# A change to a kernel

A Trainium2 kernel in raw Bass. Each change is traced through the code before it is run; then its result is given, and at the end why.

## The inputs

From the reference program:

~~~python
kernel_name = 'mk_xattn_ffn_d1_seqx_r8_d8a6bd'
~~~

The reference program's inputs, by name, type and shape:

~~~text
x: float32 [4, 512, 128]
ctx_1024: float32 [4, 154, 128]
mask_SxS2_ik0: int32 [512, 154]
L0_xattn_Wq: float32 [128, 128]
L0_xattn_bq: float32 [128]
L0_xattn_Wk: float32 [128, 128]
L0_xattn_bk: float32 [128]
L0_xattn_Wv: float32 [128, 128]
L0_xattn_bv: float32 [128]
L0_xattn_Wo: float32 [128, 128]
L0_xattn_bo: float32 [128]
L0_ffn_Wg: float32 [128, 16]
L0_ffn_W1: float32 [16, 128, 256]
L0_ffn_b1: float32 [16, 256]
L0_ffn_W11: float32 [16, 128, 256]
L0_ffn_b11: float32 [16, 256]
L0_ffn_W2: float32 [16, 256, 128]
L0_ffn_b2: float32 [16, 128]
L0_ffn_Ws1: float32 [128, 512]
L0_ffn_bs1: float32 [512]
L0_ffn_Ws11: float32 [128, 512]
L0_ffn_bs11: float32 [512]
L0_ffn_Ws2: float32 [512, 128]
L0_ffn_bs2: float32 [128]
~~~

## The kernel

This version passes the check below. Parts that the changes do not touch are left out, as marked.

~~~python
from contextlib import ExitStack
import concourse.bass as bass
from concourse import mybir
ALU = mybir.AluOpType
ACT = mybir.ActivationFunctionType
AX = mybir.AxisListType
F32 = mybir.dt.float32
F32R = mybir.dt.float32r
BF16 = mybir.dt.bfloat16
I32 = mybir.dt.int32
U32 = mybir.dt.uint32
P = 128
B, S, D = 4, 512, 128
NH, DK = 16, 8
SK = 154
SKP = 160
NG, HG = 4, 4
NE, H = 16, 256
NX = 18
NT = B * S // P
QT = S // P
TOK = B * S
EPS = 1e-5
MASKED = -float(2 ** 100)
BIG = 1e30
TILES = 2 * TOK // P + NE
# ... lines 27 to 29 left out
FILL = 8
XW = D + 2
NB = 3 * NE
C_ID = 0
C_MQ = 128
C_MK = 129
C_SELM = 130
C_SELO = 134
C_EPS = 138
C_DESC = 139
C_UP = 155
C_T128 = 283
C_TILE = C_T128 + NE
C_SPARE = C_TILE + TILES
C_DEST = C_SPARE + TILES
C_QUAD = C_DEST + 2 * NT
C_PART = C_QUAD + HG
C_WHO = C_PART + 3
C_ROW = C_WHO + 1
C_FIRST = C_ROW + 1
C_LAST = C_FIRST + 1
C_END = C_LAST + 32
V_BQ, V_BK, V_B1, V_B11 = 0, 4, 8, 12
V_END = 16
CW = SKP + P
# ... lines 55 to 62 left out
        self.eng, self.sem, self.base, self.i, self.per, self.k = eng, sem, 0, 0, 0, 0
# ... lines 64 to 72 left out
def reach(eng, sem, i, per, k):
    if isinstance(i, int) and i * per + k <= 0:
        return
    eng.wait_ge(sem, i * per + k)
# ... lines 77 to 82 left out
def build(nc, x, ctx_t, wq, wk, wv, wo, mask_q, mask_k, bias_cols, bv_rows, bo_rows, bs_rows, wg,
          b_rows, w_shared, w_up, w_down, consts, out):
    stack = ExitStack()
    with stack:
        def sb(name, shape, dt=F32):
            return stack.enter_context(nc.sbuf_tensor(name, shape, dt))
        def sem(name):
            return stack.enter_context(nc.semaphore(name))
        slot_dram = nc.dram_tensor("slot_rows", (SLOTS, XW), F32, kind="Internal").ap()
        result_dram = nc.dram_tensor("result_rows", (SLOTS + 2 * TOK, D), F32, kind="Internal").ap()
        cst = sb("cst", [P, C_END])
        vec = sb("vec", [P, V_END])
        xs = sb("xs", [P, NT, D])
        x_hi, x_lo = sb("x_hi", [P, TOK], F32R), sb("x_lo", [P, TOK], F32R)
        bn, mv = sb("bn", [P, NT, 6]), sb("mv", [P, NT, 2])
        std, rstd, nmr = sb("std", [P, NT]), sb("rstd", [P, NT]), sb("nmr", [P, NT])
        xr = [sb(f"xr{k}", [P, NT, XW]) for k in range(2)]
# ... lines 100 to 102 left out
        cum, nb, thr = (sb(n, [P, B + 1, NE]) for n in ("cum", "nb", "thr"))
        end, delta, q_new, q_jump = (sb(n, [P, B, NE]) for n in ("end", "delta", "q_new", "q_jump"))
        q_last, q_step = sb("q_last", [P, B + 1, NE]), sb("q_step", [P, NE])
        rank, piece = sb("rank", [P, QT, NE]), sb("piece", [P, QT, NE])
        scr, past = sb("scr", [P, NE, NE]), sb("past", [P, B, NE])
        te_part, te_one, te_col = sb("te_part", [P, B]), sb("te_one", [P, B + 1]), sb("te_col", [P, 1])
        slot_f, slot = sb("slot_f", [P, 2, NT]), sb("slot", [P, 2, NT], U32)
        on_t = sb("on_t", [P, S])
        xn_b = on_t[:, :].rearrange("p (q d) -> p q d", q=QT)
        zero = sb("zero", [P, FILL * XW])
        bsr = sb("bsr", [NB, D])
        wg_s, wg_hl = sb("wg_s", [P, NE]), sb("wg_hl", [P, 2 * NE], F32R)
        w_raw = sb("w_raw", [P, 2, WE])
        up_b, one_b = sb("up_b", [P, P], BF16), sb("one_b", [P, P], BF16)
        w = sb("w", [P, 2, 2, 2 * H], F32R)
        wd = sb("wd", [P, NE, 2 * D])
        wr = sb("wr", [P, NE, WU])
        b_raw = sb("b_raw", [NB, D])
        b_part, b_sel = (sb(n, [NB, D], BF16) for n in ("b_part", "b_sel"))
        b_all = sb("b_all", [P, D], BF16)
        attention = ExitStack()
# ... lines 124 to 129 stand in the diff
        wq_hi, wq_lo = sa("wq_hi", [P, NG * P], F32R), sa("wq_lo", [P, NG * P], F32R)
        wk_hi, wk_lo = sa("wk_hi", [P, NG * P], F32R), sa("wk_lo", [P, NG * P], F32R)
        wv_hi, wv_lo = sa("wv_hi", [P, D], F32R), sa("wv_lo", [P, D], F32R)
# ... lines 133 to 154 stand in the diff
        on = sa("on", [P, QT, D])
        attention.close()
# ... lines 157 to 163 left out
        yo = sb("yo", [P, 4, D])
        xo = sb("xo", [P, NT, 2, D])
# ... lines 166 to 172 stand in the diff
         xn_done, xt_done, xhi_done, xlo_done, ctx_hi_done, ctx_split, k_mm,
         k_part_done, k_stack_done, ks_done, ksl_done, v_mm, v_done, rinv_done, vx_done, vl_done, q_mm,
         q_part_done, qs_done, smax_mm, max_done, mt_mm, qmax_done, st_mm, exp_done, pv_mm, os_done, ot_mm,
# ... lines 176 to 182 stand in the diff
            "k_stack_done ks_done ksl_done v_mm v_done rinv_done vx_done vl_done q_mm q_part_done qs_done smax_mm "
# ... lines 184 to 190 stand in the diff
        ld_r = [sem(f"ld_r{c}") for c in range(B)]
        returned = [sem(f"returned{r}") for r in range(4)]
        ident = cst[:, C_ID:C_ID + P]
        def up_weights(n):
            e = block_of(n)
            return wr[:, e, :] if e < NE else wu[:, rung(n) % RW, :]
# ... lines 197 to 218 stand in the diff
            def load_rows(g):
                if g >= 2:
                    sp.wait_ge(tx_mm, g - 1)
                    sp.wait_ge(meta_done, g - 1)
                sp.dma_start(xg[:, g % 2, :, :], rows[GROUPS[g]]).then_inc(ld_g[g % 2], 16)
            ring = [n for n in range(RUN) if block_of(n) >= NE]
            def load_weights(d):
                n = block_of(ring[d])
                e = sp.value_load(te[0:1, n:n + 1], min_val=0, max_val=NE - 1)
                if d >= RW:
                    sp.wait_ge(eh_done, 2 * (ring[d - RW] + 1))
                sp.dma_start(wu[:, d % RW, :], w_up[bass.ds(e, 1), :, :].rearrange("a p n -> (a p) n")
                             ).then_inc(ld_u[d % RW], 16)
            sp.wait_ge(tile_known, 1)
            for d in range(RW):
                load_weights(d)
            sp.wait_ge(sent, 2 * NT * 16)
# ... lines 236 to 244 left out
            for r in range(4):
                sp.wait_ge(returned[r], (RUN - r + 3) // 4 * 16)
            pairs = result_dram[SLOTS:SLOTS + 2 * TOK, :].rearrange("(p t k) d -> p t k d", t=NT, k=2)
            for c in range(B):
                sp.dma_start(xo[:, QT * c:QT * c + QT, :, :], pairs[:, QT * c:QT * c + QT, :, :]).then_inc(ld_r[c], 16)
            for c in range(B):
                sp.wait_ge(out_done, c + 1)
                sp.dma_start(out[:, QT * c:QT * c + QT, :], xs[:, QT * c:QT * c + QT, :]).then_inc(stored, 16)
            sp.wait_ge(zeroed, 16)
            sp.wait_ge(stored, 16 * B)
        @block.vector
        def _(dve):
            chain = Chain(dve, dve_step)
            link = chain.then
            def statistics(tiles, rows):
# ... lines 260 to 278 stand in the diff
                return xs[:, bass.ds((b + nb) * QT + q, 1), :].rearrange("p a d -> p (a d)")
            def batch_statistics(b, nb):
                reach(dve, x1_done, b, 1, nb + 1)
                statistics(range(QT), (batch_rows(b, nb, q) for q in range(QT))).then_inc(ln_step, 1)
                reach(dve, ln_step, b, 3, 3 * nb + 1)
                for q in range(QT):
# ... lines 285 to 291 stand in the diff
                                         op0=ALU.mult, op1=ALU.mult).then_inc(ln_step, 1)
                reach(dve, ln_step, b, 3, 3 * nb + 3)
                reach(dve, turned_lo, b, 1, nb)
                reach(dve, copied, b, 1, nb)
                for q in range(QT):
                    last = dve.tensor_scalar(xn_b[:, q, :], batch_rows(b, nb, q), rstd[:, q:q + 1], nmr[:, q:q + 1],
                                             ALU.mult, ALU.add)
                last.then_inc(normed, 1)
            def batch_low(b, nb):
                reach(dve, turned_hi, b, 1, nb + 1)
                tok = bass.ds((b + nb) * S, S)
                dve.tensor_tensor(x_lo[:, tok], ps[:, T_, :], x_hi[:, tok].bitcast(F32), ALU.subtract).then_inc(turned_lo, 1)
# ... lines 304 to 308 left out
            def largest(b, of, m, one):
                tiles = slice(QT * b, QT * b + QT)
                link(dve.tensor_reduce(four(m, b), of[:, tiles, :], AX.X, ALU.max))
                link(dve.tensor_tensor(one[:, tiles, :], of[:, tiles, :], four_rows(m, b), ALU.is_equal))
            def first_of_largest(b, one):
                tiles = slice(QT * b, QT * b + QT)
# ... lines 315 to 317 left out
            def read_logits(b):
                tiles = slice(QT * b, QT * b + QT)
# ... lines 320 to 323 left out
            def pick(b, step):
                tiles = slice(QT * b, QT * b + QT)
# ... lines 326 to 339 left out
            def gates(b):
# ... lines 341 to 343 left out
                tiles = slice(QT * b, QT * b + QT)
# ... lines 345 to 348 left out
            def slots(b, step):
                tiles = slice(QT * b, QT * b + QT)
# ... lines 351 to 360 left out
                elif step == 2:
                    link(dve.tensor_tensor(delta[:, b, :], nb[:, b + 1, :], nb[:, b, :], ALU.subtract))
                    dve.tensor_tensor_scan(end[:, b, :], delta[:, b, :], zero[:, 0:NE],
                                           end[:, b - 1, NE - 1:NE] if b else float(NE), ALU.add, ALU.add).then_inc(scanned, 1)
# ... lines 365 to 374 left out
                else:
# ... lines 376 to 378 left out
                    dve.tensor_copy(slot[:, :, tiles], slot_f[:, :, tiles]).then_inc(slots_done, 1)
            def next_blocks(b):
                dve.tensor_scalar(thr[:, b + 1, :], nb[:, b + 1, :], float(P), None, ALU.mult)
                link(dve.scalar_tensor_tensor(out=q_step[:, :], in0=delta[:, b, :], scalar=0.0, in1=q_jump[:, b, :],
                                              op0=ALU.is_gt, op1=ALU.mult))
                link(dve.tensor_tensor(q_last[:, b + 1, :], q_last[:, b, :], q_step[:, :], ALU.add))
            def tile_experts():
                link(dve.tensor_scalar(past[:, :, :], end[:, :, :], cst[:, C_ROW:C_ROW + 1], None, ALU.is_le))
                link(dve.tensor_reduce(te_part[:, :], past[:, :, :], AX.X, ALU.add))
                link(dve.scalar_tensor_tensor(out=te_one[:, 0:B], in0=past[:, :, NE - 1], scalar=-float(NE), in1=te_part[:, :],
                                              op0=ALU.mult, op1=ALU.add))
# ... lines 390 to 442 stand in the diff
                                                in1=bor[:, :].unsqueeze(1).to_broadcast([P, B, D]),
                                                op0=ALU.add, op1=ALU.add)
            def key_stack(b, m):
                reach(dve, k_part_done, b, 4, m + 1)
                reach(dve, ks_done, b, 16, 4 * m - 4)
                dve.scalar_tensor_tensor(out=k_stack[:, m % 2, :], in0=ps[:, Q_, 0:SKP],
                                         scalar=vec[:, V_BK + m % 4:V_BK + m % 4 + 1], in1=k_part[:, m % 2, :].bitcast(F32),
                                         op0=ALU.add, op1=ALU.subtract).then_inc(k_stack_done, 1)
            def q_stack(b, m):
                reach(dve, q_part_done, b, 4, m + 1)
                reach(dve, st_mm, b, 20, 5 * m + 5 - 20)
                dve.scalar_tensor_tensor(out=qs[:, m % 4, :], in0=ps[:, Q_, :],
                                         scalar=vec[:, V_BQ + m % 4:V_BQ + m % 4 + 1], in1=q_part[:, m % 2, :].bitcast(F32),
                                         op0=ALU.add, op1=ALU.subtract).then_inc(qs_done, 1)
            def row_max(b, m, q):
                for a in range(2):
                    reach(dve, smax_mm, b, 32, 8 * m + 2 * q + a + 1)
                    dve.tensor_reduce(mpad[:, m % 2, q, 96 + 2 * a:98 + 2 * a],
                                      ps[:, KS_ + a, 0:2 * SK].rearrange("p (c k) -> p c k", c=2),
                                      AX.X, ALU.max, negate=True).then_inc(max_done, 1)
            def normalize(b, m):
# ... lines 464 to 467 left out
                dve.reciprocal(rinv[:, :, :], o[:, :, :, DK]).then_inc(rinv_done, 1)
# ... lines 469 to 472 left out
            def value_rows(b, nb):
# ... lines 474 to 476 left out
                dve.tensor_tensor(v_all[:, :, :], ps[:, M_, 0:2 * D].rearrange("p (a n) -> p a n", a=2),
                                  bvr[:, :].unsqueeze(1).to_broadcast([P, 2, D]), ALU.add).then_inc(v_done, 1)
            def add_attention(b, nb):
                reach(dve, x1_mm, b, 1, nb + 1)
                tiles = bass.ds((b + nb) * QT, QT)
                dve.tensor_tensor(xs[:, tiles, :], ps[:, T_, :].rearrange("p (q d) -> p q d", q=QT), xs[:, tiles, :],
                                  ALU.add).then_inc(x1_done, 1)
            def bias_step(k):
# ... lines 485 to 494 left out
                else:
                    ins = dve.tensor_tensor(b_raw[:, :], b_raw[:, :], b_part[:, :], ALU.subtract)
                ins.then_inc(b_step, 1)
            def batch(b):
                last = b == B - 1
                for g in range(NG):
# ... lines 501 to 508 stand in the diff
                        gates(b - 2)
                    if g == 1 and b >= 2:
# ... lines 511 to 514 left out
                        key_stack(b, g + 2)
                    if g == 3 and b:
# ... lines 517 to 522 stand in the diff
                        next_blocks(b - 2)
                    if g == 3 and b:
# ... lines 525 to 530 stand in the diff
                        add_attention(b, -1)
                        batch_statistics(b, -1)
# ... lines 533 to 549 left out
                    if b == 0 and g in (1, 2):
                        if g == 1:
                            dve.wait_ge(ld_b, 32)
# ... lines 553 to 575 stand in the diff
            def linear_half(k):
                u = k % 4
# ... lines 578 to 581 left out
                dve.scalar_tensor_tensor(out=f_h[:, k % RF, :], in0=ps[:, AB_ + 2 * (k % 2) + 1, :],
                                         scalar=vec[:, V_B11 + u:V_B11 + u + 1], in1=f_s[:, k % 2, :],
                                         op0=ALU.add, op1=ALU.mult).then_inc(h_done, 1)
            def add_shared(c):
                dve.wait_ge(w2_mm, 2 * c + 2)
                rows = xs[:, QT * c:QT * c + QT, :]
                dve.tensor_tensor(rows, ps[:, SUM_[c % 2], :].rearrange("p (q d) -> p q d", q=QT), rows,
                                  ALU.add).then_inc(x2_done, 1)
# ... lines 590 to 631 left out
            def meta(g):
                dve.wait_ge(ld_g[g % 2], 16 * (g // 2) + 16)
                cols = slice(4 * g, 4 * g + 4)
# ... lines 635 to 638 left out
            def hidden(n):
# ... lines 640 to 642 left out
                for c in range(2):
                    dve.wait_ge(esilu_done, 2 * n + c + 1)
                    cols = slice(P * c, P * c + P)
# ... lines 646 to 669 left out
        def _(pool):
# ... lines 671 to 684 left out
            def values(b, m):
                reach(pool, v_done, b, 1, m // 4 + 1)
                reach(pool, pv_mm, b, 20, 5 * m + 5 - 20)
                cols = slice(32 * (m % 4), 32 * (m % 4) + 32)
                pool.tensor_copy(vx[:, HG * (m % 4):HG * (m % 4) + HG, 0:DK],
                                 v_all[:, 0, cols].rearrange("p (h d) -> p h d", d=DK)).then_inc(vx_done, 1)
                pool.tensor_tensor(vl[:, m % 4, :, 0:DK],
                                   v_all[:, 1, cols].rearrange("p (j d) -> p j d", d=DK),
                                   cst[:, C_QUAD:C_QUAD + HG].unsqueeze(2).to_broadcast([P, HG, DK]),
                                   ALU.mult).then_inc(vl_done, 1)
            def split_weights(e):
                pool.wait_ge(ld_f[e], 16)
                pool.tensor_copy(w[:, e, 0, :], w_raw[:, e, 0:2 * H]).then_inc(w_split, 1)
                pool.wait_ge(w_split, 2 * e + 1)
                pool.tensor_tensor(w[:, e, 1, :], w_raw[:, e, 0:2 * H], w[:, e, 0, :].bitcast(F32), ALU.subtract).then_inc(w_split, 1)
            def send(c, pairs):
                pool.wait_ge(slots_done, c + 1)
                pool.wait_ge(copied, c + 1)
                for i in pairs:
                    t, k = QT * c + i // 2, i % 2
                    pool.indirect_dma_start(out=slot_dram[:, :],
                                            out_offset=bass.IndirectOffsetOnAxis(ap=slot[:, k, t:t + 1], axis=0),
                                            in_=xr[k][:, t, :], in_offset=None).then_inc(sent, 16)
            def batch(b):
                last = b == B - 1
                for g in range(NG):
                    if not last or g + 2 < NG:
                        key_stacks(b, g + 2)
                    if not last or g + 1 < NG:
                        values(b, g + 1)
                    if g == 1 and b < B - 1:
                        context_low(b + 1)
                    if g and b >= 2:
# ... lines 718 to 731 stand in the diff
            send(B - 1, range(2 * QT))
            for n in range(RUN):
                pool.wait_ge(yo_done, n + 1)
                pool.indirect_dma_start(out=result_dram[:, :],
                                        out_offset=bass.IndirectOffsetOnAxis(ap=dest[:, n:n + 1], axis=0),
# ... lines 737 to 747 stand in the diff
            def copy_rows(b, nb):
                for k in range(2):
                    last = act.activation(xr[k][:, bass.ds((b + nb) * QT, QT), 0:D], xn_b[:, :, :], ACT.Copy)
                last.then_inc(copied, 1)
            def gate_exp(b):
                act.wait_ge(ex_in, b + 1)
# ... lines 754 to 769 stand in the diff
                reach(act, k_stack_done, b, 4, m - 1)
                act.activation(k_part[:, m % 2, :], ps[:, Q_, 0:SKP], ACT.Identity, bias=mbk[:, m % 4:m % 4 + 1],
                               scale=cst[:, C_MK:C_MK + 1]).then_inc(k_part_done, 1)
            def q_hi(b, m):
                reach(act, q_mm, b, 4, m + 1)
                reach(act, qs_done, b, 4, m - 1)
                act.activation(q_part[:, m % 2, :], ps[:, Q_, :], ACT.Identity, bias=mbq[:, m % 4:m % 4 + 1],
                               scale=cst[:, C_MQ:C_MQ + 1]).then_inc(q_part_done, 1)
            def q_max_rows(b, m):
                reach(act, mt_mm, b, 4, m + 1)
                act.activation(qs[96:128, m % 4, :], ps[96:128, M_, :], ACT.Copy).then_inc(qmax_done, 1)
            def exponent(b, g, t):
# ... lines 782 to 784 left out
                act.activation(pf[:, n % RP, :], ps[:, ST_ + n % 2, :], ACT.Exp, scale=DK ** -0.5).then_inc(exp_done, 1)
            def context_high(b, nb):
                reach(act, k_mm, b, 4, 4 * nb)
                reach(act, v_mm, b, 1, nb)
                act.activation(c_hi[:, :], ctx_s[:, bass.ds(b + nb, 1), :].rearrange("p a n -> p (a n)"),
                               ACT.Copy).then_inc(ctx_hi_done, 1)
            def outputs(b, g):
                reach(act, pv_mm, b, 20, 5 * g + 5)
                reach(act, ot_mm, b, 4, g)
                act.activation(o_s[:, :], ps[:, O_, :], ACT.Copy).then_inc(os_done, 1)
            def turned_outputs(b, nb):
                reach(act, ont_mm, b, 1, nb + 1)
                reach(act, x1_mm, b, 1, nb)
                act.activation(on_t[:, :], ps[:, T_, :], ACT.Copy).then_inc(ont_done, 1)
            def batch(b):
                last = b == B - 1
                for g in range(NG):
# ... lines 802 to 809 left out
                        outputs(b, g - 1)
                    if g == 1 and b:
# ... lines 812 to 818 stand in the diff
                    if next2:
                        q_hi(b, g + 2)
# ... lines 821 to 826 stand in the diff
                        copy_rows(b, -1)
# ... lines 828 to 838 stand in the diff
            for b in range(B):
                batch(b)
            def silu(k):
# ... lines 842 to 844 left out
                act.activation(f_s[:, k % 2, :], ps[:, AB_ + 2 * (k % 2), :], ACT.Silu,
                               bias=vec[:, V_B1 + u:V_B1 + u + 1]).then_inc(silu_done, 1)
# ... lines 847 to 862 left out
            def x_group(g):
                act.wait_ge(tx_mm, g + 1)
                if g >= 2:
                    act.wait_ge(lin_mm, 4 * (g - 1))
                act.activation(x_t[:, g % 2, :], ps[:, TX_ + g % 2, :], ACT.Copy).then_inc(xgt_done, 1)
            def silu_tile(n):
                act.wait_ge(gate_mm, n + 1)
                for c in range(2):
                    if n >= 2:
                        act.wait_ge(eh_done, 2 * (n - 2) + c + 1)
                    cols = slice(P * c, P * c + P)
                    act.activation(e_s[:, n % 2, cols], ps[:, A_ + n % 2, cols], ACT.Silu,
                                   bias=up_weights(n)[:, 2 * H + c:2 * H + c + 1]).then_inc(esilu_done, 1)
# ... lines 876 to 881 left out
        def _(pe):
            def split_mm(out_ap, w_hi_ap, w_lo_ap, m_hi_ap, m_lo_ap, start=True, stop=True):
                pe.matmul(out_ap, w_hi_ap, m_hi_ap, start=start, stop=False)
                pe.matmul(out_ap, w_hi_ap, m_lo_ap, start=False, stop=False)
# ... lines 886 to 896 stand in the diff
                w = slice(P * (m % 4), P * (m % 4) + P)
# ... lines 898 to 903 stand in the diff
            def values(b, nb):
                reach(pe, qmax_done, b, 4, 4 * nb)
                reach(pe, lg_done, b, 1, nb - 1)
                for a, w in enumerate((slice(0, P), slice(SKP, SKP + P))):
                    last = split_mm(ps[:, M_, D * a:D * a + D], c_hi[:, w], c_lo[:, w], wv_hi[:, :], wv_lo[:, :])
# ... lines 909 to 930 left out
            def scores(b, m, t):
# ... lines 932 to 941 left out
                pe.matmul(o, lhs, qs[:, g, :], start=t == 0, stop=True).then_inc(st_mm, 1)
# ... lines 943 to 956 left out
            def turn_out(b, m):
                reach(pe, os_done, b, 4, m + 1)
                reach(pe, on_done, b, 4, m)
                if m % 4 == 0:
# ... lines 961 to 966 stand in the diff
            def turn_normed(b, nb):
                reach(pe, normed, b, 1, nb + 1)
                if nb:
                    reach(pe, on_done, b, 4, 1)
                for q in range(QT):
                    last = pe.transpose(ps[:, T_, P * q:P * q + P], xn_b[:, q, :], ident)
# ... lines 973 to 1009 left out
            def batch(b):
                last = b == B - 1
                for g in range(NG):
                    next1, next2 = not last or g + 1 < NG, not last or g + 2 < NG
                    scores(b, g, 2)
                    if next2:
                        keys(b, g + 2)
# ... lines 1017 to 1020 left out
                    if g == 3 and not last:
# ... lines 1022 to 1027 stand in the diff
                    if g == 1 and b:
                        project(b, -1)
# ... lines 1030 to 1047 left out
                        weighted(b, g, t)
                    if next2:
# ... lines 1050 to 1071 stand in the diff
            for b in range(B):
                batch(b)
            def first(k):
                reach(pe, silu_done, 0, 0, k - 1)
                reach(pe, h_done, 0, 0, k - 1)
                e, u, tok = k % 4 // 2, k % 2, slice(k // 4 * S, k // 4 * S + S)
                for m, done in ((0, a_mm), (1, b_mm)):
                    cols = slice(H * m + P * u, H * m + P * u + P)
                    split_mm(ps[:, AB_ + 2 * (k % 2) + m, :], w[:, e, 0, cols], w[:, e, 1, cols], x_hi[:, tok],
                             x_lo[:, tok]).then_inc(done, 1)
# ... lines 1082 to 1135 left out
            def up(n):
                g = n // 4
                weights, d = up_weights(n), rung(n)
# ... lines 1139 to 1210 left out
def kernel(x, ctx_1024, mask_SxS2_ik0, L0_xattn_Wq, L0_xattn_bq, L0_xattn_Wk, L0_xattn_bk, L0_xattn_Wv, L0_xattn_bv,
# ... lines 1212 to 1222 left out
    ctx_t = np.zeros((D, B, CW), np.float32)
# ... lines 1224 to 1233 left out
    arrays = {
# ... lines 1235 to 1243 left out
        "bv_rows": np.tile(np.asarray(L0_xattn_bv), (P, 1)),
        "bo_rows": np.tile(np.asarray(L0_xattn_bo), (P, 1)),
# ... lines 1246 to 1261 left out
~~~

## The check

Each version is built for the chip and then run in the instruction-level simulator with its race detector on. The run must end, and the outputs must be finite and agree with the reference within bounds. A version can fail by a data race, a semaphore race, a deadlock, NaN or inf, wrong values, a read of memory that it has not written, or a refusal by the build. The simulator fills memory that was never written with NaN and refuses most reads of bytes that still belong to an earlier tile.

## Change 1, to the kernel above

~~~diff
--- before.py
+++ after.py
@@ -124,6 +124,7 @@
         def sa(name, shape, dt=F32):
             return attention.enter_context(nc.sbuf_tensor(name, shape, dt))
         bor, row_nan = sa("bor", [P, D]), sa("row_nan", [P, QT])
+        row_any, row_inv = sa("row_any", [P, QT]), sa("row_inv", [P, QT])
         wo_s, bvr, ctx_s = sa("wo_s", [P, D]), sa("bvr", [P, D]), sa("ctx_s", [P, B, CW])
         identb = sa("identb", [P, P], BF16)
         mq_b, mk_b = sa("mq_b", [P, QT, SK], BF16), sa("mk_b", [P, S], BF16)
@@ -133,22 +134,17 @@
         mbq, mbk = sa("mbq", [P, NG]), sa("mbk", [P, NG])
         mpad = sa("mpad", [P, 2, QT, P])
         vx, vl = sa("vx", [P, NH, 32]), sa("vl", [P, NG, HG, 32])
+        c_hi, c_lo = sa("c_hi", [P, CW], F32R), sa("c_lo", [P, CW], F32R)
+        k_part, k_stack = sa("k_part", [P, 2, SKP], F32R), sa("k_stack", [P, 2, SKP])
+        ks, ksl = sa("ks", [P, NH, SKP], F32R), sa("ksl", [P, NG, HG, 32], F32R)
+        v_all = sa("v_all", [P, 2, D])
+        q_part, qs = sa("q_part", [P, 2, S], F32R), sa("qs", [P, NG, S], F32R)
         setup = ExitStack()
         def ss(name, shape, dt=F32):
             return setup.enter_context(nc.sbuf_tensor(name, shape, dt))
         wq_raw, wk_raw, wv_raw = ss("wq_raw", [P, NG * P]), ss("wk_raw", [P, NG * P]), ss("wv_raw", [P, D])
         mq_raw, mk_raw = ss("mq_raw", [P, QT, SK], I32), ss("mk_raw", [P, S], I32)
-        key_on = ss("key_on", [P, QT, SK])
-        row_any, row_inv = ss("row_any", [P, QT]), ss("row_inv", [P, QT])
         setup.close()
-        c_hi, c_lo = sa("c_hi", [P, CW], F32R), sa("c_lo", [P, CW], F32R)
-        k_part, k_stack = sa("k_part", [P, 2, SKP], F32R), sa("k_stack", [P, 2, SKP])
-        ks, ksl = sa("ks", [P, NH, SKP], F32R), sa("ksl", [P, NG, HG, 32], F32R)
-        v_all = sa("v_all", [P, 2, D])
-        q_part, qs = sa("q_part", [P, 2, S], F32R), sa("qs", [P, NG, S], F32R)
-        tokens = ExitStack()
-        xn = tokens.enter_context(nc.sbuf_tensor("xn", [P, NT, D], F32))
-        tokens.close()
         pf = sa("pf", [P, RP, S])
         o_s = sa("o_s", [P, S])
         rinv = sa("rinv", [P, QT, HG])
@@ -166,7 +162,6 @@
         f_s, f_h = sb("f_s", [P, 2, S]), sb("f_h", [P, RF, S])
         ps = stack.enter_context(nc.psum_tensor("ps", [P, 8, 512], F32))
         Q_, M_, KS_, ST_, O_, T_ = 0, 1, 2, 4, 6, 7
-        X_ = (0, 4, 5, 6)
         AB_, SUM_ = 2, (0, 6)
         TX_, A_, B_, Y_ = 0, 2, 4, 6
         (ld_x, ld_c, ld_w, ld_m, ld_ctx, ld_b, zeroed, dve_step, cleared, scanned, consts_done, whi_done, ln_var, ln_std, ln_step, normed, turned_mm, turned_hi, turned_lo, lgt_mm,
@@ -176,7 +171,7 @@
          on_done, ont_mm, ont_done, x1_mm, x1_done, w_split, b_step, lg_done, ex_in, ex_done, copied, sel_done,
          rank_mm, rank_read, slots_done, sent, tile_known, te_summed, te_mm, a_mm, b_mm, silu_done, h_done, w2_mm,
          x2_done, tx_mm, xgt_done, meta_done, gate_mm, lin_mm, esilu_done, eh_done,
-         ey_mm, yo_done, out_done, stored, ld_d) = (sem(n) for n in (
+         ey_mm, yo_done, out_done, stored, ld_wk, ld_wq, ld_xr, ld_cr, ld_wr, pool_cleared, bias_done, wlo_done, ld_d) = (sem(n) for n in (
             "ld_x ld_c ld_w ld_m ld_ctx ld_b zeroed dve_step cleared scanned "
             "consts_done whi_done ln_var ln_std ln_step normed turned_mm turned_hi turned_lo lgt_mm "
             "xn_done xt_done xhi_done xlo_done ctx_hi_done ctx_split k_mm k_part_done "
@@ -184,7 +179,7 @@
             "max_done mt_mm qmax_done st_mm exp_done pv_mm os_done ot_mm on_done ont_mm ont_done x1_mm x1_done "
             "w_split b_step lg_done ex_in ex_done copied sel_done rank_mm rank_read slots_done sent tile_known te_summed te_mm a_mm b_mm "
             "silu_done h_done w2_mm x2_done tx_mm xgt_done meta_done "
-            "gate_mm lin_mm esilu_done eh_done ey_mm yo_done out_done stored ld_d").split())
+            "gate_mm lin_mm esilu_done eh_done ey_mm yo_done out_done stored ld_wk ld_wq ld_xr ld_cr ld_wr pool_cleared bias_done wlo_done ld_d").split())
         ld_f = [sem(f"ld_f{par}") for par in range(2)]
         ld_g = [sem(f"ld_g{par}") for par in range(2)]
         ld_u = [sem(f"ld_u{r}") for r in range(RW)]
@@ -197,22 +192,27 @@
         block = stack.enter_context(nc.Block())
         @block.sync
         def _(sp):
-            sp.dma_start(xs[:, :, :], x).then_inc(ld_x, 16)
+            sp.dma_start(xs[:, 0:QT, :], x[:, 0:QT, :]).then_inc(ld_x, 16)
             sp.dma_start(cst[:, :], consts).then_inc(ld_c, 16)
+            sp.dma_start(wk_raw[:, :], wk).then_inc(ld_wk, 16)
+            sp.dma_start(wq_raw[:, :], wq).then_inc(ld_wq, 16)
             sp.dma_start(vec[:, :], bias_cols).then_inc(ld_c, 16)
-            for dst, src in ((wk_raw, wk), (wv_raw, wv), (wq_raw, wq), (bor, bo_rows), (wg_s, wg), (wo_s, wo),
-                             (bvr, bv_rows)):
-                sp.dma_start(dst[:, :], src).then_inc(ld_w, 16)
+            sp.dma_start(ctx_s[:, 0:1, :], ctx_t[:, 0:1, :]).then_inc(ld_ctx, 16)
             sp.dma_start(mq_raw[:, :, :], mask_q).then_inc(ld_m, 16)
             sp.dma_start(mk_raw[:, :], mask_k).then_inc(ld_m, 16)
-            sp.dma_start(ctx_s[:, :, :], ctx_t).then_inc(ld_ctx, 16)
+            for dst, src in ((wv_raw, wv), (bvr, bv_rows), (wg_s, wg)):
+                sp.dma_start(dst[:, :], src).then_inc(ld_w, 16)
+            sp.dma_start(xs[:, QT:NT, :], x[:, QT:NT, :]).then_inc(ld_xr, 16)
+            sp.dma_start(ctx_s[:, 1:B, :], ctx_t[:, 1:B, :]).then_inc(ld_cr, 16)
+            for dst, src in ((bor, bo_rows), (wo_s, wo)):
+                sp.dma_start(dst[:, :], src).then_inc(ld_wr, 16)
             for e in range(2):
                 sp.dma_start(w_raw[:, e, :], w_shared[e, :, :]).then_inc(ld_f[e], 16)
             sp.dma_start(b_raw[:, :], b_rows).then_inc(ld_b, 16)
             sp.dma_start(bsr[:, :], bs_rows).then_inc(ld_b, 16)
             sp.dma_start(wd[:, :, :], w_down.rearrange("e p n -> p e n")).then_inc(ld_d, 16)
             sp.dma_start(wr[:, :, :], w_up.rearrange("e p n -> p e n")).then_inc(ld_d, 16)
-            sp.wait_ge(cleared, 1)
+            sp.wait_ge(pool_cleared, 1)
             sp.dma_start(slot_dram.rearrange("(p a s) n -> p a (s n)", p=P, s=FILL),
                          zero[:, :].unsqueeze(1).to_broadcast([P, TILES // FILL, FILL * XW])).then_inc(zeroed, 16)
             rows = slot_dram.rearrange("(g j p) n -> g p j n", p=P, j=4)
@@ -260,19 +260,23 @@
                 for t, row in zip(tiles, rows):
                     last = dve.bn_stats(bn[:, t, :], row)
                 return last
-            def first_statistics():
-                link(statistics(range(NT), (xs[:, t, :] for t in range(NT))))
-                for t in range(NT):
+            def block_statistics(c):
+                tiles = range(QT * c, QT * c + QT)
+                link(statistics(tiles, (xs[:, t, :] for t in tiles)))
+                for t in tiles:
                     last = dve.bn_aggr(mv[:, t, :], bn[:, t, :])
-                last.then_inc(ln_var, 1)
-            def first_scales():
-                dve.wait_ge(ln_std, 1)
-                link(dve.reciprocal(rstd[:, :], std[:, :]))
-                link(dve.scalar_tensor_tensor(out=nmr[:, :], in0=mv[:, :, 0], scalar=-1.0, in1=rstd[:, :],
+                return last
+            def scales(count, cols):
+                dve.wait_ge(ln_std, count)
+                link(dve.reciprocal(rstd[:, cols], std[:, cols]))
+                link(dve.scalar_tensor_tensor(out=nmr[:, cols], in0=mv[:, cols, 0], scalar=-1.0, in1=rstd[:, cols],
                                               op0=ALU.mult, op1=ALU.mult))
             def norm_block(c):
-                for t in range(QT * c, QT * c + QT):
-                    last = dve.tensor_scalar(xn[:, t, :], xs[:, t, :], rstd[:, t:t + 1], nmr[:, t:t + 1],
+                if c:
+                    dve.wait_ge(xt_done, c)
+                for q in range(QT):
+                    t = QT * c + q
+                    last = dve.tensor_scalar(xn_b[:, q, :], xs[:, t, :], rstd[:, t:t + 1], nmr[:, t:t + 1],
                                              ALU.mult, ALU.add)
                 last.then_inc(xn_done, 1)
             def batch_rows(b, nb, q):
@@ -285,7 +289,7 @@
                     last = dve.bn_aggr(mv[:, q, :], bn[:, q, :])
                 last.then_inc(ln_var, 1)
             def batch_norm(b, nb):
-                reach(dve, ln_std, b, 1, nb + 2)
+                reach(dve, ln_std, b, 1, nb + 3)
                 dve.reciprocal(rstd[:, 0:QT], std[:, 0:QT]).then_inc(ln_step, 1)
                 reach(dve, ln_step, b, 3, 3 * nb + 2)
                 dve.scalar_tensor_tensor(out=nmr[:, 0:QT], in0=mv[:, 0:QT, 0], scalar=-1.0, in1=rstd[:, 0:QT],
@@ -390,53 +394,55 @@
                 dve.tensor_reduce(te_col[:, :], te_one[:, :], AX.X, ALU.add).then_inc(te_summed, 1)
             def low_block(c):
                 dve.wait_ge(xhi_done, c + 1)
-                dve.tensor_tensor(x_lo[:, c * S:(c + 1) * S], ps[:, X_[c], :],
+                dve.tensor_tensor(x_lo[:, c * S:(c + 1) * S], ps[:, T_, :],
                                   x_hi[:, c * S:(c + 1) * S].bitcast(F32), ALU.subtract).then_inc(xlo_done, 1)
             dve.memset(mpad[:, :, :, :], 0.0)
-            dve.memset(vx[:, :, :], 0.0)
-            dve.memset(vl[:, :, :, :], 0.0)
-            dve.memset(one_b[:, :], 1.0)
+            dve.memset(b_all[:, :], 0.0)
             for v, first in ((cum, 0), (nb, 1), (thr, P)):
                 dve.memset(v[:, 0, :], float(first))
-            dve.memset(b_all[:, :], 0.0)
-            link(dve.memset(zero[:, :], 0.0))
-            dve.memset(vx[:, :, DK:DK + 1], 1.0)
-            for j in range(HG):
-                last = dve.memset(vl[32 * j:32 * j + 32, :, j, DK:DK + 1], 1.0)
-            last.then_inc(cleared, 1)
             dve.wait_ge(ld_x, 16)
-            first_statistics()
-            weights = ((wk_hi, wk_lo, wk_raw), (wv_hi, wv_lo, wv_raw), (wq_hi, wq_lo, wq_raw),
-                       (wg_hl[:, 0:NE], wg_hl[:, NE:2 * NE], wg_s))
-            dve.wait_ge(whi_done, 1)
-            for hi, lo, raw in weights:
+            block_statistics(0).then_inc(ln_var, 1)
+            for count, (hi, lo, raw) in enumerate(((wk_hi, wk_lo, wk_raw), (wq_hi, wq_lo, wq_raw))):
+                if count:
+                    scales(1, slice(0, QT))
+                    norm_block(0)
+                dve.wait_ge(whi_done, count + 1)
                 dve.tensor_tensor(lo[:, :], raw[:, :], hi[:, :].bitcast(F32), ALU.subtract)
-            first_scales()
-            norm_block(0)
             dve.wait_ge(ld_c, 32)
-            dve.tensor_copy(up_b[:, :], cst[:, C_UP:C_UP + P])
-            dve.tensor_copy(q_last[:, 0, :], cst[:, C_TILE:C_TILE + NE])
-            dve.tensor_copy(te_one[:, B:B + 1], cst[:, C_FIRST:C_FIRST + 1])
-            for k in range(2):
-                dve.tensor_copy(xr[k][:, :, D + 1:D + 2], cst[:, C_DEST + NT * k:C_DEST + NT * k + NT].unsqueeze(2))
+            dve.tensor_scalar(mbk[:, :], vec[:, V_BK:V_BK + NG], cst[:, C_MK:C_MK + 1], None, ALU.mult)
+            dve.tensor_scalar(mbq[:, :], vec[:, V_BQ:V_BQ + NG], cst[:, C_MQ:C_MQ + 1], None,
+                              ALU.mult).then_inc(bias_done, 1)
             dve.tensor_copy(identb[:, :], ident)
-            dve.tensor_scalar(mbq[:, :], vec[:, V_BQ:V_BQ + NG], cst[:, C_MQ:C_MQ + 1], None, ALU.mult)
-            dve.tensor_scalar(mbk[:, :], vec[:, V_BK:V_BK + NG], cst[:, C_MK:C_MK + 1], None, ALU.mult)
             low_block(0)
-            dve.wait_ge(ld_m, 32)
-            link(dve.tensor_scalar(key_on[:, :, :], mq_raw[:, :, :], 0.0, None, ALU.not_equal))
-            link(dve.tensor_reduce(row_any[:, :], key_on[:, :, :], AX.X, ALU.max))
-            link(dve.reciprocal(row_inv[:, :], row_any[:, :]))
-            link(dve.tensor_tensor(row_nan[:, :], row_any[:, :], row_inv[:, :], ALU.mult))
-            link(dve.tensor_scalar(row_nan[:, :], row_nan[:, :], -1.0, None, ALU.add))
-            low = 96 + HG
-            for i in range(2):
-                dve.memset(mpad[:, i, :, low + SK - P:low + SK - P + 1], MASKED)
-                dve.tensor_scalar(mpad[:, i, :, low:low + SK - P], mq_raw[:, :, P:SK], 0.0, MASKED, ALU.is_equal, ALU.mult)
-            for dst, src in ((mq_b[:, :, :], mq_raw[:, :, :]), (mk_b[:, :], mk_raw[:, :])):
-                last = dve.tensor_scalar(dst, src, 0.0, MASKED, ALU.is_equal, ALU.mult)
-            last.then_inc(consts_done, 1)
-            norm_block(1)
+            def masks():
+                dve.wait_ge(ld_m, 32)
+                for dst, src in ((mq_b[:, :, :], mq_raw[:, :, :]), (mk_b[:, :], mk_raw[:, :])):
+                    last = dve.tensor_scalar(dst, src, 0.0, MASKED, ALU.is_equal, ALU.mult)
+                last.then_inc(consts_done, 1)
+                low = 96 + HG
+                for i in range(2):
+                    dve.memset(mpad[:, i, :, low + SK - P:low + SK - P + 1], MASKED)
+                    dve.tensor_scalar(mpad[:, i, :, low:low + SK - P], mq_raw[:, :, P:SK], 0.0, MASKED, ALU.is_equal,
+                                      ALU.mult)
+            def other_lows():
+                dve.wait_ge(whi_done, 4)
+                for hi, lo, raw in ((wv_hi[:, :], wv_lo[:, :], wv_raw[:, :]),
+                                    (wg_hl[:, 0:NE], wg_hl[:, NE:2 * NE], wg_s[:, :])):
+                    last = dve.tensor_tensor(lo, raw, hi.bitcast(F32), ALU.subtract)
+                last.then_inc(wlo_done, 1)
+            def routing_constants():
+                dve.tensor_copy(up_b[:, :], cst[:, C_UP:C_UP + P])
+                dve.tensor_copy(q_last[:, 0, :], cst[:, C_TILE:C_TILE + NE])
+                dve.tensor_copy(te_one[:, B:B + 1], cst[:, C_FIRST:C_FIRST + 1])
+                dve.memset(one_b[:, :], 1.0)
+                for k in range(2):
+                    dve.tensor_copy(xr[k][:, :, D + 1:D + 2], cst[:, C_DEST + NT * k:C_DEST + NT * k + NT].unsqueeze(2))
+            def empty_rows():
+                link(dve.tensor_reduce(row_nan[:, :], mq_b[:, :, :], AX.X, ALU.max))
+                link(dve.tensor_scalar(row_any[:, :], row_nan[:, :], 0.0, None, ALU.is_equal))
+                link(dve.reciprocal(row_inv[:, :], row_any[:, :]))
+                link(dve.tensor_tensor(row_nan[:, :], row_any[:, :], row_inv[:, :], ALU.mult))
+                link(dve.tensor_scalar(row_nan[:, :], row_nan[:, :], -1.0, None, ALU.add))
             def add_bias(q):
                 rows = xs[:, :, :].rearrange("p (b q) d -> p b q d", q=QT)[:, :, q, :]
                 return dve.scalar_tensor_tensor(out=rows, in0=rows, scalar=row_nan[:, q:q + 1],
@@ -501,8 +507,18 @@
                     next1, next2 = not last or g + 1 < NG, not last or g + 2 < NG
                     if g == 3 and b:
                         read_logits(b - 1)
+                    if b == 0 and g:
+                        if g == 1:
+                            scales(2, slice(QT, NT))
+                        norm_block(g)
                     if next1:
                         row_max(b, g + 1, 1)
+                    if b == 0 and g == 0:
+                        dve.wait_ge(ld_xr, 16)
+                        block_statistics(1)
+                    if b == 1 and g == 0:
+                        add_bias(0)
+                        add_bias(1)
                     if g == 3 and b:
                         pick(b - 1, 0)
                     if g == 0 and b >= 2:
@@ -517,6 +533,14 @@
                         pick(b - 1, 1)
                     if next1:
                         row_max(b, g + 1, 2)
+                    if b == 0 and g == 0:
+                        block_statistics(2)
+                    if b == 0 and g == 3:
+                        dve.wait_ge(ld_wr, 32)
+                        empty_rows()
+                    if b == 1 and g == 0:
+                        add_bias(2)
+                        add_bias(3)
                     if g == 0 and b >= 2:
                         slots(b - 2, 0)
                     if g == 1 and b >= 2:
@@ -525,6 +549,12 @@
                         pick(b - 1, 2)
                     if next1:
                         row_max(b, g + 1, 3)
+                    if b == 0 and g == 0:
+                        block_statistics(3).then_inc(ln_var, 1)
+                    if b == 0 and g:
+                        low_block(g)
+                    if b == 0 and g == 3:
+                        routing_constants()
                     if g == 0 and b >= 2:
                         slots(b - 2, 1)
                     if g == 1 and b:
@@ -553,23 +583,17 @@
                             link(dve.tensor_tensor(b_raw[:, :], b_raw[:, :], bsr[:, :], ALU.add))
                         for k in range(5 * g - 5, 5 * g):
                             bias_step(k)
-            norm_block(2)
             key_stack(0, 0)
-            norm_block(3)
+            masks()
+            other_lows()
             q_stack(0, 0)
-            low_block(1)
             row_max(0, 0, 0)
             key_stack(0, 1)
             row_max(0, 0, 1)
-            low_block(2)
             row_max(0, 0, 2)
             q_stack(0, 1)
             row_max(0, 0, 3)
             value_rows(0, 0)
-            low_block(3)
-            for q in range(QT):
-                last = add_bias(q)
-            link(last)
             row_max(0, 1, 0)
             for b in range(B):
                 batch(b)
@@ -718,14 +742,20 @@
                         if g == 1 and b == 2:
                             pool.wait_ge(zeroed, 16)
                         send(b - 2, range(3 * g - 3, min(3 * g, 2 * QT)))
-            split_weights(0)
-            split_weights(1)
-            pool.wait_ge(cleared, 1)
+            pool.memset(vx[:, :, :], 0.0)
+            pool.memset(vl[:, :, :, :], 0.0)
+            pool.memset(zero[:, :], 0.0).then_inc(pool_cleared, 1)
+            pool.wait_ge(pool_cleared, 1)
             pool.wait_ge(ld_c, 32)
+            pool.memset(vx[:, :, DK:DK + 1], 1.0)
+            pool.tensor_copy(vl[:, :, :, DK:DK + 1], cst[:, C_QUAD:C_QUAD + HG].unsqueeze(1).unsqueeze(3).to_broadcast([P, NG, HG, 1])).then_inc(cleared, 1)
             context_low(0)
             key_stacks(0, 0)
             key_stacks(0, 1)
+            pool.wait_ge(cleared, 1)
             values(0, 0)
+            split_weights(0)
+            split_weights(1)
             for b in range(B):
                 batch(b)
             send(B - 2, range(2 * QT))
@@ -737,11 +767,11 @@
                                         in_=yo[:, n % 4, :], in_offset=None).then_inc(returned[n % 4], 16)
         @block.scalar
         def _(act):
-            def std_dev(n):
-                act.activation(std[:, 0:n], mv[:, 0:n, 1], ACT.Sqrt, bias=cst[:, C_EPS:C_EPS + 1]).then_inc(ln_std, 1)
+            def std_dev(cols):
+                act.activation(std[:, cols], mv[:, cols, 1], ACT.Sqrt, bias=cst[:, C_EPS:C_EPS + 1]).then_inc(ln_std, 1)
             def batch_std(b, nb):
-                reach(act, ln_var, b, 1, nb + 2)
-                std_dev(QT)
+                reach(act, ln_var, b, 1, nb + 3)
+                std_dev(slice(0, QT))
             def batch_high(b, nb):
                 reach(act, turned_mm, b, 1, nb + 1)
                 act.activation(x_hi[:, bass.ds((b + nb) * S, S)], ps[:, T_, :], ACT.Copy).then_inc(turned_hi, 1)
@@ -754,16 +784,14 @@
                 act.activation(ex[:, QT * b:QT * b + QT], m2[:, QT * b:QT * b + QT], ACT.Exp).then_inc(ex_done, 1)
             def high_block(c):
                 act.wait_ge(xt_done, c + 1)
-                act.activation(x_hi[:, c * S:(c + 1) * S], ps[:, X_[c], :], ACT.Copy).then_inc(xhi_done, 1)
-            act.wait_ge(ld_w, 112)
-            for hi, raw in ((wk_hi, wk_raw), (wv_hi, wv_raw), (wq_hi, wq_raw), (wg_hl[:, 0:NE], wg_s)):
-                last = act.activation(hi[:, :], raw[:, :], ACT.Copy)
-            last.then_inc(whi_done, 1)
+                act.activation(x_hi[:, c * S:(c + 1) * S], ps[:, T_, :], ACT.Copy).then_inc(xhi_done, 1)
+            act.wait_ge(ld_wk, 16)
+            act.activation(wk_hi[:, :], wk_raw[:, :], ACT.Copy).then_inc(whi_done, 1)
             act.wait_ge(ld_c, 32)
             act.wait_ge(ln_var, 1)
-            std_dev(NT)
-            high_block(0)
-            act.wait_ge(consts_done, 1)
+            std_dev(slice(0, QT))
+            act.wait_ge(ld_wq, 16)
+            act.activation(wq_hi[:, :], wq_raw[:, :], ACT.Copy).then_inc(whi_done, 1)
             act.wait_ge(ld_ctx, 16)
             def k_hi(b, m):
                 reach(act, k_mm, b, 4, m + 1)
@@ -812,7 +840,11 @@
                         turned_outputs(b, -1)
                     exponent(b, g, 2)
                     if g == 1 and not last:
+                        if b == 0:
+                            act.wait_ge(ld_cr, 16)
                         context_high(b, 1)
+                    if b == 0 and g:
+                        high_block(g)
                     exponent(b, g, 3)
                     if g == 2 and b:
                         batch_high(b, -1)
@@ -821,6 +853,9 @@
                     if next1:
                         q_max_rows(b, g + 1)
                     exponent(b, g, 4)
+                    if b == 0 and g == 0:
+                        act.wait_ge(ln_var, 2)
+                        std_dev(slice(QT, NT))
                     if g == 3 and last:
                         gate_exp(b - 1)
                     if g == 2 and b:
@@ -828,11 +863,13 @@
                     if g == 1 and b:
                         batch_std(b, -1)
             context_high(0, 0)
-            high_block(1)
+            act.wait_ge(ld_w, 48)
+            for hi, raw in ((wv_hi[:, :], wv_raw), (wg_hl[:, 0:NE], wg_s)):
+                act.activation(hi, raw[:, :], ACT.Copy).then_inc(whi_done, 1)
+            high_block(0)
+            act.wait_ge(bias_done, 1)
             k_hi(0, 0)
-            high_block(2)
             q_hi(0, 0)
-            high_block(3)
             k_hi(0, 1)
             q_hi(0, 1)
             q_max_rows(0, 0)
@@ -886,11 +923,12 @@
                 return pe.matmul(out_ap, w_lo_ap, m_hi_ap, start=False, stop=stop)
             def turn_block(c):
                 pe.wait_ge(xn_done, c + 1)
+                if c >= 2:
+                    pe.wait_ge(on_done, c - 1)
                 for q in range(QT):
-                    last = pe.transpose(ps[:, X_[c], P * q:P * q + P], xn[:, QT * c + q, :], ident)
+                    last = pe.transpose(ps[:, T_, P * q:P * q + P], xn_b[:, q, :], ident)
                 last.then_inc(xt_done, 1)
             pe.wait_ge(ld_c, 32)
-            turn_block(0)
             def keys(b, m):
                 reach(pe, ctx_split, b, 1, m // 4 + 1)
                 reach(pe, qs_done, b, 4, m)
@@ -898,6 +936,8 @@
                 split_mm(ps[:, Q_, 0:SKP], wk_hi[:, w], wk_lo[:, w], c_hi[:, 0:SKP], c_lo[:, 0:SKP]).then_inc(k_mm, 1)
             def queries(b, m):
                 reach(pe, k_stack_done, b, 4, m + 1)
+                if b == 0 and m >= NG:
+                    pe.wait_ge(xlo_done, m // 4 + 1)
                 tok = bass.ds(b * S + m // 4 * S, S)
                 w = slice(P * (m % 4), P * (m % 4) + P)
                 split_mm(ps[:, Q_, :], wq_hi[:, w], wq_lo[:, w], x_hi[:, tok], x_lo[:, tok]).then_inc(q_mm, 1)
@@ -961,6 +1001,8 @@
                     reach(pe, x1_done, b, 1, m // 4)
                 if m % 4 == 1:
                     reach(pe, turned_lo, b, 1, m // 4)
+                if b == 0 and 0 <= m < QT - 1:
+                    pe.wait_ge(xlo_done, m + 2)
                 for q in range(QT):
                     last = pe.transpose(ps[:, T_, P * q:P * q + P], o_s[:, P * q:P * q + P], ident)
                 last.then_inc(ot_mm, 1)
@@ -1022,6 +1064,8 @@
                         values(b, 1)
                     if g == 1 and b:
                         turn_batch(b, -1)
+                    if b == 0 and g:
+                        turn_block(g)
                     scores(b, g, 3)
                     if next1:
                         score_rows(b, g + 1, 2)
@@ -1050,22 +1094,21 @@
                         score_rows(b, g + 2, 0)
                     if g == 2 and b:
                         logits(b, -1)
+            pe.wait_ge(whi_done, 1)
+            turn_block(0)
+            keys(0, 0)
             pe.wait_ge(xlo_done, 1)
+            queries(0, 0)
             pe.wait_ge(consts_done, 1)
-            keys(0, 0)
-            turn_block(1)
-            turn_block(2)
-            queries(0, 0)
-            turn_block(3)
             score_rows(0, 0, 0)
             keys(0, 1)
             score_rows(0, 0, 1)
             queries(0, 1)
             score_rows(0, 0, 2)
+            pe.wait_ge(wlo_done, 1)
             values(0, 0)
             score_rows(0, 0, 3)
             turn_max(0, 0)
-            pe.wait_ge(xlo_done, B)
             scores(0, 0, 0)
             scores(0, 0, 1)
             score_rows(0, 1, 0)
~~~

### Trace

1. The diff, in order.
- SBUF: `row_any`, `row_inv` join the attention stack. `c_hi` … `qs` move ahead of `setup`. `key_on`, `xn` and the bank list `X_` go.
- Semaphores: `ld_wk ld_wq ld_xr ld_cr ld_wr pool_cleared bias_done wlo_done` are added.
- Sync: `xs`, `ctx_s` and the weight loads are split; the zero store waits `pool_cleared`.
- Vector: statistics go per block, scales for block 0 and then for blocks 1 to 3 together; `norm_block` writes `xn_b`; `low_block` reads bank `T_`; masks, lows and routing constants become functions; `add_bias` moves to b=1, g=0; batch 0 gets the blocks 1 to 3.
- Pool: memsets of `vx`, `vl`, `zero`; `split_weights` later.
- Scalar: the split high parts, `std_dev(cols)`, `high_block(g)` in batch 0.
- Tensor: `turn_block` into `T_`, with new waits on `xlo_done` and `on_done`.

2. Names. Both name lists gain the same nine-word tail, ending `ld_d`, in one order. The per-partition growth is two [P, 4] fp32 buffers, 32 bytes of data, while `key_on` and `xn` go. Closed.

3. Load counts. `ld_w` now gets three DMAs, 48, and Scalar waits 48. `ld_wr` gets 32 and Vector waits 32 before `empty_rows`. `ld_xr` is waited before `block_statistics(1)`, `ld_cr` before `context_high(0, 1)`. `bvr` is read by `value_rows(0, 0)`, after `whi_done >= 4`, which Scalar posts only past `ld_w`. `wo_s` is first needed by `project(1, -1)`; Tensor has by then taken `max_done` counts from Vector work queued behind the `ld_wr` wait. The counts agree.

4. Aliasing. `pf`, `o_s` and later buffers may now lie over `wq_raw` … `mk_raw`. Can `pf` be written while `mq_raw` is read for `mpad`, after `consts_done`? The first `exponent` needs maxima from `row_max(0, 0, 0..3)`, queued behind `masks()` and `other_lows()`. The raw reads have finished by then.

5. Start chain. Vector: `block_statistics(0)` gives `ln_var` 1; it waits `whi_done` 1, writes `wk_lo`; `scales(1)` waits `ln_std` 1. Scalar: `wk_hi` (1), `ln_var` 1, `std_dev`, then `wq_hi` (2). No cycle. Does `keys(0, 0)` read `wk_lo` too early? `turn_block(0)` waits `xn_done` 1, posted after the `wk_lo` write. `queries(0, 0)` waits `xlo_done` 1, posted after `wq_lo`. Scalar's `high_block(0)` needs `xt_done` 1, which does not depend on `xhi_done`. `k_hi` waits `bias_done`, which Vector posts before `low_block(0)`. `values(0, 0)` has `wlo_done`. Each link is present.

6. `ln_var`/`ln_std` counts. Increments: 1 at block 0, 2 at block 3, then one per batch. `batch_std(1, -1)` wants 1 + 2 = 3; `batch_norm(1, -1)` wants 3 as well; b=3 wants 5. In g=0 Vector posts `ln_var` 2 right after `row_max(0, 1, 3)`. Scalar waits it after `exponent(0, 0, 4)`, and Vector waits `ln_std` 2 only at g=1. They meet.

7. `xn_b` is `on_t`. Block c=1, 2, 3: `norm_block(c)` waits `xt_done` c, so Tensor has read block c-1. `turned_outputs(1, -1)` overwrites `on_t` after `ont_mm`, issued after `turn_block(3)`; matmuls complete in program order by the Trainium skill (TensorE page). Covered.

8. Bank `T_` in batch 0, shared by `turn_block` and `turn_out`. `turn_block(0)` is read by `high_block(0)`, then `low_block(0)` (ordered by `xhi_done`). `turn_block(1)`: Tensor already waited `xlo_done` 1. `turn_out(0, 0)` waits `xlo_done` 2; `turn_block(2)` waits `on_done` 1; `turn_out(0, 1)` waits 3; `turn_block(3)` waits `on_done` 2; `turn_out(0, 2)` waits 4; `turn_out` at m=3 waits `on_done` 3. No two engines meet in the bank, which the Trainium skill (PSUM page) would report as a collision.

9. Can those waits deadlock? `turn_out(0, g-1)` must stand behind `turn_block(g)` on Tensor, and `normalize` behind `low_block(g)` on Vector. The calls sit in omitted lines. The printed ones give Scalar `outputs(b, g - 1)` before `exponent(b, g, 2)`, and Tensor `turn_block(g)` between `scores(b, g, 2)` and `scores(b, g, 3)`. Nothing printed contradicts the needed order. For the rest: `norm_block(g)` precedes `row_max(0, g+1, 1)`; `turn_block(g)` follows `scores(0, g, 2)`; `high_block(g)` follows `exponent(0, g, 2)`; `low_block(g)` follows `row_max(0, g+1, 3)`. The printed chain runs forward.

10. Tokens of later batches. `queries(0, 4)` at g=2 waits `xlo_done` 2. `queries(1, 4)` reads block 2 with no wait of its own, but Tensor has passed `xlo_done` 4 in `turn_out(0, 2)`. Closed by queue order.

11. `add_bias` at b=1, g=0 is no longer linked. Is it ordered before `add_attention(1, -1)`, a same-engine read after write? The Trainium skill (VectorE page) says the drain alone does not make this safe. `add_attention` waits `x1_mm` 1 from `project(1, -1)` in g=1. Before it, Tensor's score work for m=1 of that batch takes `max_done` from `row_max(1, 1, 3)`, issued behind `add_bias(3)`. The order exists through Tensor.

12. `row_nan`. `mq_b` is 0 or -2^100, exact in bf16. A row with some key gives max 0, `row_any` 1, result 1·1 − 1 = 0; an empty row gives 0·inf, as the old formula did. All five steps are linked. `norm_block(3)` reads unbiased `xs` before `add_bias`. Values hold.

13. Pool. `vx`, `vl`, `zero` are cleared and `pool_cleared` waited; then the ones. `vl[:, :, :, DK:DK+1]` takes `C_QUAD` broadcast to [128, 4, 4, 1], the same partition-group mask that `values` multiplies by, where the old code wrote ones to partitions 32j..32j+31. Pool waits `cleared` before `values(0, 0)`. Pool touches SBUF only. Vector's scan reads `zero` at b=2, long after it has waited Pool's `ks_done` counts. Ordered.

14. `mpad`: the initial memset is followed by linked statistics, then the MASKED columns from 100 up; `row_max` writes 96..99. `up_b`, `one_b`, `q_last` and the `xr` tails are written at b=0, g=3, ahead of the routing of batch 0. `one_b` could have an earlier reader only in omitted lines.

15. Weighing. No fault follows from the printed lines. The riskiest new access is `turn_block(g)` sharing bank `T_` with `turn_out`; `pe.wait_ge(on_done, c - 1)` and `pe.wait_ge(xlo_done, m + 2)` close it. The remaining risk is the omitted placement of `turn_out` and `normalize`. A pass is forecast.

Verdict before the run: it passes the check (chance of passing: 77 in 100).

### Result

The version passed the check. It also gave the right result on a Trainium2 chip.

## Why change 1 passed

A near version read memory that it had not written, or went out of bounds:

~~~text
RuntimeError: Attempt to read data for sbuf tensor b_all (id: 62) accessed memory that's partially uninitialized
~~~

From that version to this one:

~~~diff
--- before.py
+++ after.py
@@ -398,4 +398,5 @@
                                   x_hi[:, c * S:(c + 1) * S].bitcast(F32), ALU.subtract).then_inc(xlo_done, 1)
             dve.memset(mpad[:, :, :, :], 0.0)
+            dve.memset(b_all[:, :], 0.0)
             for v, first in ((cum, 0), (nb, 1), (thr, P)):
                 dve.memset(v[:, 0, :], float(first))
~~~

The easiest place to break is the reshuffled block of Vector memsets. The change deletes `dve.memset(b_all[:, :], 0.0)` from its old place, between the `cum`/`nb`/`thr` fills and `link(dve.memset(zero[:, :], 0.0))`. It writes the same line again directly after the `mpad` memset. Nearby clears move elsewhere: `vx`, `vl` and `zero` to Pool, `one_b` to `routing_constants()`.

`b_all` is `[P, D]`, 128 partitions, while its likely sources `b_part`, `b_sel` and `b_raw` are `[NB, D]`, 3 * 16 = 48 rows. Later steps therefore likely fill only part of it, and a reader takes more. Those writer and reader lines are left out.

The near version differs only in lacking this memset. Its message names `b_all` and says "partially uninitialized", so other writes did land and the memset covers the rest. The deciding rule is the checker's, shown by the message: every byte that a checked read takes must have been written.

Some of the other moves hold on printed waits. Bank `T_` is kept apart by `pe.wait_ge(on_done, c - 1)` and `pe.wait_ge(xlo_done, m + 2)`, `zero` by `sp.wait_ge(pool_cleared, 1)`, and the `vx`/`vl` ones from the memsets before them by `pool.wait_ge(pool_cleared, 1)`.

The trace in hindsight. The forecast was right, but the trace never names `b_all`: step 1 lists only Pool's memsets of "`vx`, `vl`, `zero`", and step 14 treats `mpad` and the routing constants alone. The place where the near version failed was thus not tested. Steps 5, 7 and 8 carry the forecast, and their counts recompute correctly.

Step 2 is false: "Both name lists gain the same nine-word tail". `ld_d` stood there already, so each list gains eight names. Its growth figure of 32 bytes is also unproven: `c_hi` to `qs` no longer lie over the `setup` buffers, which now start behind them, and whether the peak grows by more depends on left-out sizes such as `RP`.

Step 9 rests on the left-out positions of `turn_out` and `normalize`, step 11 partly on left-out `max_done` waits, step 13 on the unseen contents of `C_QUAD`, and step 14 on unseen readers of `one_b`. The pass in the simulator settles these for that check; the correct chip result agrees with them.

To carry over. When a change moves a run of start-up memsets between places and engines, list each buffer cleared before and find its clear afterwards, above all for a 128-partition buffer whose apparent sources have fewer rows.
